# Graph network layer: edge messages, mean aggregation by destination, node update

A Trainium2 kernel in raw Bass, and a series of changes to it. Each change is traced through the code, then its result is given.

Edges are handled in blocks of 256, four blocks to a loop body. For each block GpSimd gathers source rows into `a_edge`, SP loads `b_win` and, for two blocks at a time, `rel`, and DVE builds `onehot_t`; PE then transposes and expands these into `bank[k % 2]`. ACT and DVE split the relu of that bank into high and low parts of `h1`, PE multiplies them by `w2` onto a bias that ACT's `put_b2` has copied into one of the four `H2` banks, and ACT and DVE split the result into `h2_hi` and `h2_lo`. In step k PE also forms the product of block k - `AHEAD` and sums block k - `BACK` through `onehot` into one of two `sums` banks, which DVE adds to `agg`. Counting semaphores order the engines, with extra counts for the last blocks, and after the loop the means feed the node update.

## The inputs

The reference program's inputs, by name, type and shape:

~~~text
x: float32 [6250, 128]
src: int32 [100000]
dst: int32 [100000]
L0_gnn_Wm1: float32 [256, 256]
L0_gnn_bm1: float32 [256]
L0_gnn_Wm2: float32 [256, 256]
L0_gnn_bm2: float32 [256]
L0_gnn_Wm3: float32 [256, 128]
L0_gnn_bm3: float32 [128]
L0_gnn_Wn1: float32 [256, 256]
L0_gnn_bn1: float32 [256]
L0_gnn_Wn2: float32 [256, 128]
L0_gnn_bn2: float32 [128]
~~~

## The kernel

This version passes the check below. Parts that the changes do not touch are left out, as marked.

~~~python
from contextlib import ExitStack
import numpy as np
import concourse.bass as bass
from concourse import mybir
F32 = mybir.dt.float32
F32R = mybir.dt.float32r
I32 = mybir.dt.int32
I16 = mybir.dt.int16
ALU = mybir.AluOpType
ACT = mybir.ActivationFunctionType
AX = mybir.AxisListType
P = 128
TB = 2
EB = TB * P
U = 4
R = 4
RB = 4
RC = 2
AHEAD = 2
BACK = 5
LAG = AHEAD + 1
XB = 7
XA = 5
SPAN = 64
STRIDE = 96
QUARTER = 32
EPS = 1e-5
WHY = "worked out from nodes' numbers"
def gnn_layer(nc, x, src, dst, Wm1, bm1, Wm2, bm2, Wm3, bm3, Wn1, bn1, Wn2, bn2, out):
    N, D = x.shape
    (E,) = src.shape
    H = Wm1.shape[1]
    KH = H // P
    NW = -(-N // P)
    NLAST = N - (NW - 1) * P
    NBE = -(-E // EB)
    NB = -(-NBE // U) * U
    GR = 4
    BG = NB // GR
    NI = NB // U
    PAD_DST = NW * P - 1
    GW = 4
    NG = -(-NW // GW)
    HC = H + 2
    NFE = (NW * P - 1) // SPAN
    assert D == P and H == 2 * P and BG <= P and NI >= 5 and BACK == U + 1 and NW >= 4 and NW * P > N
    assert NW % GW == 1
    assert NG >= 11 and NW <= 64 and NFE < 128 and U == R and U % RB == 0 and U == 2 * RC
    a_table = nc.dram_tensor("a_table", [NW * P, H], F32, kind="Internal").ap()
    b_table = nc.dram_tensor("b_table", [(NW * P + SPAN) * 2, H], F32, kind="Internal").ap()
    rel_dram = nc.dram_tensor("rel_dram", [NB, EB], I16, kind="Internal").ap()
    mm_dram = nc.dram_tensor("mm_dram", [NB, 2], I32, kind="Internal").ap()
    with ExitStack() as ctx:
        def sb(name, shape, dt):
            return ctx.enter_context(nc.sbuf_tensor(name, shape, dt))
        def sem(name):
            return ctx.enter_context(nc.semaphore(name))
        f_x = sb("f_x", [P, NW, D], F32)
        agg = sb("agg", [P, (NW + 1) * HC], F32)
        iota16 = sb("iota16", [P, TB, P], I16)
        node_half_i = sb("node_half_i", [P, NFE + 1], I32)
        node_half = sb("node_half", [P, NFE + 1], F32)
        first_node = sb("first_node", [P, NW], F32)
        from_quarter = sb("from_quarter", [P, P // QUARTER], F32)
        to_quarter = sb("to_quarter", [P, P // QUARTER], F32)
        src_idx = sb("src_idx", [P, NB * TB], I32)
        dst_col = sb("dst_col", [P, NB * TB], F32)
        words_sp = sb("words_sp", [1, NB], I32)
        words_act = sb("words_act", [1, NB + 2 * U], I32)
        words_pe = sb("words_pe", [1, NB + 2 * U], I32)
        words_dve = sb("words_dve", [1, NB + 2 * U], I32)
        flags_act = sb("flags_act", [1, NI], I32)
        w2 = sb("w2", [P, 2, KH, H], F32R)
        b2_bc = sb("b2_bc", [P, TB, H], F32)
        b3_rows = sb("b3_rows", [P, H], F32R)
        bn2_rows = sb("bn2_rows", [P, D], F32R)
        wc = sb("wc", [P, 2, KH, H], F32R)
        wn2 = sb("wn2", [P, KH, D], F32)
        bn1_col = sb("bn1_col", [P, KH], F32)
        ones2 = sb("ones2", [P, P], F32R)
        ident = sb("ident", [P, P], F32)
        a_edge = sb("a_edge", [P, R * TB, H], F32)
        rel = sb("rel", [P, RC, 2 * EB], I16)
        b_win = sb("b_win", [P, RB, H], F32R)
        b_far = sb("b_far", [P, H], F32R)
        onehot_t = sb("onehot_t", [P, 3, EB], F32R)
        onehot = sb("onehot", [P, U + 1, TB, P], F32R)
        h1 = sb("h1", [P, U, 2, KH * EB], F32R)
        h2_hi = sb("h2_hi", [P, U, TB, HC], F32R)
        h2_lo = sb("h2_lo", [P, U, TB, H], F32R)
        FAR = 2
        FURTHER = U
        WORK = 11910
        work = sb("work", [P, WORK], F32)
        bank = [ctx.enter_context(nc.psum_tensor(f"bank{i}", [P, 512], F32)) for i in range(4)]
        sums = ctx.enter_context(nc.psum_tensor("sums", [P, 1024], F32))
        bank += [sums[:, 0:512], sums[:, 512:1024]]
        bank += [ctx.enter_context(nc.psum_tensor(f"bank{i}", [P, 512], F32)) for i in range(6, 8)]
        SUM = 4
        H2 = (2, 3, 6, 7)
        wab = h1[:, 0, :, :]
        b1_bc = rel[:, :, :].rearrange("p c e -> p (c e)").bitcast(F32)[:, 0:H]
# ... lines 103 to 106 left out
        x_parts += [[b_win[:, 2 * a:2 * a + 2, :] for a in range(2)]]
        assert XB == len(x_parts)
        wna = onehot_t[:, 0:2, :]
        class Carve:
            def __init__(self, region, limit):
                self.region, self.at, self.limit = region, 0, limit
# ... lines 113 to 172 left out
        F_ROW, F_UPD = 5, 4
        F_HID = ((2, 3), (6, 7))
# ... lines 175 to 224 left out
        s_hxa = sem("s_hx_copied")
        s_bz = sem("s_b_end_stored")
        s_zero = sem("s_agg_zeroed")
        s_g = [sem(f"s_gathered{k}") for k in range(R)]
        s_rc = [sem(f"s_rel_loaded{c}") for c in range(RC)]
        s_bw = [sem(f"s_b_win_loaded{c}") for c in range(RB)]
        s_bf = sem("s_b_far_loaded")
        s_ot = [sem(f"s_onehot_t_made{k}") for k in range(U)]
        s_otf = sem("s_far_onehot_t_made")
        s_ex = sem("s_expanded")
        s_exf = sem("s_far_expanded")
        s_h1h = sem("s_h1_hi")
        s_h1l = [sem(f"s_h1_lo{k}") for k in range(U)]
        s_w2 = sem("s_last_h2_product")
        s_bits = sem("s_banks_written")
        s_sz = sem("s_sum_bank_zeroed")
        s_h2h = sem("s_h2_hi")
        s_h2l = [sem(f"s_h2_lo{k}") for k in range(U)]
        s_ohm = sem("s_further_onehot_made")
        s_mask = sem("s_quarter_masks")
        s_wrap = sem("s_edges_wrapped")
        s_sg = sem("s_last_segments_summed")
        s_sgm = sem("s_further_segments_summed")
        s_add = sem("s_sums_added")
        s_fw = sem("s_wn2_loaded")
        s_xr = [sem(f"s_x_again_loaded{k}") for k in range(3)]
        s_f1 = sem("s_count_clamped")
        s_f2 = sem("s_count_inverted")
        s_fm = sem("s_mean")
        s_fmt = sem("s_mean_transposed")
        s_fc = sem("s_features_copied")
        s_fse = sem("s_hx_in_bank")
        s_flo = sem("s_features_lo")
        s_fnb = sem("s_shift_made")
# ... lines 259 to 271 left out
        def size(g):
            return min(GW, NW - g * GW) if 0 <= g < NG else 0
        def node_rows(table, g, each=1):
            n = size(g)
            return table[g * GW * P * each:(g * GW + n) * P * each, :].rearrange("(p n) c -> p (n c)", n=n * each)
        def columns(at, n):
            return at if n == GW else at[:, 0, 0:n * P]
        def in_pairs(at, n):
            return at[:, 0:n * P].rearrange("p (q c) -> p q c", q=2) if n == GW else at[:, 0:n * P]
        def x_part(g, a):
            return columns(x_parts[g % XB][a], size(g))
        def x_part_of(g, a, w):
            return x_parts[g % XB][a][:, w // 2, w % 2 * P:(w % 2 + 1) * P]
        def b_groups(g):
            return [NG - 2, NG - 1] if g == NG else [g - 1] if 1 <= g < NG - 1 else []
        TWICE = (XA, XA + 3)
        def x_groups(g):
            done = max(g - XA, 0) + sum(XA <= t < g for t in TWICE)
            return list(range(done, NG if g == NG else min(done + 1 + (g in TWICE), NG))) if g >= XA else []
        X_LAST = [NG - 1, NG - 2, NG - 3]
        assert x_groups(NG) == sorted(X_LAST) and all(g >= XB + x for x in range(NG - 3) for g in (XB + x,)
                                                      if x not in x_groups(g))
        X_ORDER = [k for k in range(NG - 3)] + X_LAST
        def x_banks(k):
            return (2, 3) if k == NG - 2 else (6, 7)
        def x_nth(k):
            return X_ORDER.index(k) + 1
        BOTH = (NG - 4) // 3 * 3
        def b_at(g):
            return g % 3 if g < BOTH else (g - BOTH) % 2
        def b_uses(k, g):
            return sum(b_at(j) == k for j in range(g))
        def by_nodes(at, g, w):
            n = size(g)
            return at[:, 0:n * P].rearrange("p (w j a) -> p j a w", w=n, j=n)[:, w, :, :] if n == GW \
                else at[:, 0:P]
        def pair(g, q):
            return 2 * g + q + 1
        def f_hid(g, h):
            at = g * GW * HC + h * size(g) * P
            return agg[:, at:at + size(g) * P]
        def by_dve(g):
            return g >= NG - 4
        def f_y(g):
            return hx[0][:, g * GW * P:(g * GW + size(g)) * P]
        def f_out(g):
            return hx[1][:, g * GW * P:(g * GW + size(g)) * P].rearrange("p (w d) -> p w d", d=D)
        def bodies(e, body):
            body(0)
            body(1)
            with nc.Fori(2, NI - 1, engines=bass.OrderedEngineSet([e.engine]), head_slot={e.engine: 0}) as i:
                body(i)
            body(NI - 1)
        def there(i, k):
            return not isinstance(i, int) or 0 <= U * i + k < NBE
        def among_last(i, k, n):
            return isinstance(i, int) and U * i + k >= NBE - n
        def nth_last(i, k, n):
            return U * i + k - (NBE - n) + 1
        def steps(i, back=BACK):
            return range(U + back) if isinstance(i, int) and i == NI - 1 else range(U)
        def words_of(i, back=BACK):
            return -(-len(steps(i, back)) // U) * U
        def nth(i, k, each=1):
            return i * each + k // U * each + each
        def load_words(e, words, first, n, top):
            return nc.values_load_multi_w_load_instructions(
                words[0:1, bass.ds(first, n)], engines=[e.engine], min_val=0, max_val=top,
                skip_runtime_bounds_check_because=WHY)[1]
        def within(v, low, top):
            return nc.s_assert_within(v, low, top, skip_runtime_bounds_check_because=WHY)
        ACT_TOP = PAD_DST + 2**13 * NFE
        PE_TOP = NFE + 128 * (NW - 1) + 2**13
        DVE_TOP = 255 + 256 + 512 * NFE + 2**16 * (NW - 1) + 2**22
# ... lines 346 to 356 left out
        NPAIR = pair(NG - 1, (size(NG - 1) + 1) // 2 - 1)
        block = ctx.enter_context(nc.Block())
        @block.sync
        def _(sp):
            def load_x(g):
                if g < NG - 1:
                    sp.dma_start(f_x[:, g * GW:(g + 1) * GW, :].rearrange("p n d -> p (n d)"), node_rows(x, g)
                                 ).then_inc(s_x[g], 16)
                else:
                    sp.wait_ge(s_xz, 1)
                    sp.dma_start(f_x[0:NLAST, NW - 1, :], x[N - NLAST:N, :]).then_inc(s_x[g], 16)
            load_x(0)
            sp.dma_start(w_stage[:, 0:2 * H].rearrange("p (k h) -> p k h", k=2),
# ... lines 370 to 390 left out
            for t in range(TB):
                sp.dma_start(b2_bc[:, t, :], bm2.partition_broadcast(P)).then_inc(s_b2, 16)
            sp.dma_start(w3[:, :, :], Wm3.rearrange("(k p) d -> p k d", p=P)).then_inc(s_w3, 16)
            for k in range(2):
# ... lines 395 to 399 left out
            def last_pair(g):
                return pair(g, (size(g) + 1) // 2 - 1)
# ... lines 402 to 429 left out
                sp.wait_ge(s_bs[k], 16 * b_uses(k, NG))
            sp.wait_ge(s_rw, 11)
            def body(i):
                first = load_words(sp, words_sp, i * U, U, PAD_DST)
                for k in range(U):
                    if there(i, k - RB):
                        sp.wait_ge(s_ex, i * U + (k - RB + (2 if k % 2 == 0 else 1)))
                    if k % 2 == 0:
                        sp.dma_start(rel[:, k // 2, :].rearrange("p (b e) -> p b e", b=2),
                                     rel_dram[bass.ds(i * U + k, 2), :].partition_broadcast(P)
                                     ).then_inc(s_rc[k // 2], 16)
                    if there(i, k):
                        if not isinstance(i, int) or i > 0:
                            sp.wait_ge(s_g[k % R], nth(i, k, 16 * TB))
                        sp.dma_start(b_win[:, k % RB, :].bitcast(F32),
                                     b_table[bass.ds(first[k] * 2, P), :]).then_inc(s_bw[k % RB], 16)
            bodies(sp, body)
            def load_x_again(g):
                if g < NG - 1:
                    sp.dma_start(x_res[:, g % 3, :, :].rearrange("p n d -> p (n d)"), node_rows(x, g)
                                 ).then_inc(s_xr[g % 3], 16)
                else:
                    sp.dma_start(x_res[0:NLAST, g % 3, 0, :], x[N - NLAST:N, :]).then_inc(s_xr[g % 3], 16)
            for g in range(3):
                load_x_again(g)
            for g in range(NG):
# ... lines 456 to 459 left out
                if g < NG - 1:
                    sp.dma_start(node_rows(out, g), f_out(g).rearrange("p n d -> p (n d)")).then_inc(s_fst[g % 2], 16)
                else:
                    sp.dma_start(out[N - NLAST:N, :], f_out(g)[0:NLAST, 0, :]).then_inc(s_fst[g % 2], 16)
            for k in range(2):
                sp.wait_ge(s_fst[k], 16 * ((NG + 1 - k) // 2))
        @block.gpsimd
        def _(pool):
# ... lines 468 to 472 left out
            pool.memset(edges_in[:, (2 * GR - 1) * EB:2 * GR * EB], 0).then_inc(s_pad, 1)
            pool.memset(f_x[:, NW - 1, :], 0.0).then_inc(s_xz, 1)
            pool.memset(ones2[:, :].bitcast(F32), 0.0).then_inc(s_zeros, 1)
            for rows in (b3_rows, bn2_rows):
# ... lines 477 to 480 left out
            pool.iota(node_half_i[:, :], pattern=[[P, NFE + 1]], base=0, channel_multiplier=1,
                      allow_small_or_imprecise_dtypes=True).then_inc(s_const, 1)
            pool.iota(first_node[:, :], pattern=[[P, NW]], base=0, channel_multiplier=0,
                      allow_small_or_imprecise_dtypes=True).then_inc(s_const, 1)
            pool.iota(iota16[:, :, :], pattern=[[0, TB], [1, P]], base=0, channel_multiplier=0,
                      allow_small_or_imprecise_dtypes=True).then_inc(s_const, 1)
            pool.memset(zeros[:, :], 0.0).then_inc(s_const, 1)
# ... lines 488 to 512 left out
            for k in range(2):
                pool.wait_ge(s_as[k], 16 * ((NG + 1 - k) // 2))
            pool.wait_ge(s_bs[2], 16 * b_uses(2, NG))
            pool.wait_ge(s_ec, GR)
            for b in range(NBE):
                if b >= R:
                    pool.wait_ge(s_ex, b - R + 1)
                for t in range(TB):
                    pool.indirect_dma_start(a_edge[:, b % R * TB + t, :], None, a_table,
                                            bass.IndirectOffsetOnAxis(ap=src_idx[:, b * TB + t:b * TB + t + 1],
                                                                      axis=0)
                                            ).then_inc(s_g[b % R], 16)
            pool.wait_ge(s_w2, LAG)
            for k in range(2):
                pool.memset(f_row[k].bitcast(F32), 0.0).then_inc(s_frz, 1)
        @block.scalar
        def _(act):
            act.wait_ge(s_w, 16)
            act.copy(wab[:, 0, :], w_stage[:, 0:2 * H]).then_inc(s_hi, 1)
            def edge_columns(n, col):
                for g in range(GR):
                    act.wait_ge(s_et, n * GR + g // 2 * 2 + 2)
                    act.copy(col[:, g * BG * TB:(g + 1) * BG * TB].rearrange("p (b t) -> p t b", t=TB),
                             bank[6 + g // 2][:, g % 2 * TB * BG:(g % 2 + 1) * TB * BG]
                             .rearrange("p (t b) -> p t b", t=TB)).then_inc(s_ec, 1)
            def b_hi(k):
                n = size(k)
                for q in range((n + 1) // 2):
                    m = min(n - 2 * q, 2)
                    act.wait_ge(s_pb, pair(k, q))
                    if q == 0 and b_uses(b_at(k), k):
                        act.wait_ge(s_bs[b_at(k)], 16 * b_uses(b_at(k), k))
                    if q == 0 and k == 2:
                        act.wait_ge(s_efs, 1)
                        act.wait_ge(s_efd, 1)
                        act.wait_ge(s_wrap, 1)
                    act.copy(b_out[b_at(k)][:, 2 * q:2 * q + m, 0, :],
                             bank[4 + q][:, 0:m * H].rearrange("p (w h) -> p w h", h=H)).then_inc(s_bh, 1)
            def copy_hx(k):
                n = size(k)
                act.wait_ge(s_hx, x_nth(k))
                for h, to in enumerate((hx[0], hx_more)):
                    act.activation(to[:, k * GW * P:(k * GW + n) * P], bank[x_banks(k)[h]][:, 0:n * P],
                                   ACT.Identity, bias=bn1_col[:, h:h + 1]).then_inc(s_hxa, 1)
            for g in range(NG + 1):
                n = size(g)
                if n:
                    act.wait_ge(s_xt, g + 1)
                    if g >= XB:
                        act.wait_ge(s_hx, g - XB + 1)
                    act.copy(x_part(g, 0), in_pairs(bank[g % 2], n)).then_inc(s_xh, 1)
                if g == 3:
                    act.wait_ge(s_wn, 16)
                    act.copy(wna[:, 0, :], wn1[:, 0, :]).then_inc(s_hi, 1)
                if g == 4:
                    edge_columns(0, src_idx)
                if g == 5:
                    act.wait_ge(s_w2in, 16)
                    act.copy(w2[:, 0, :, :].rearrange("p k h -> p (k h)"), w_stage[:, 2 * H:4 * H]
                             ).then_inc(s_hi, 1)
                    act.wait_ge(s_rows, 16)
                    act.copy(rows_hi[0:2, :].bitcast(F32R), rows_in[0:2, :]).then_inc(s_hi, 1)
                    act.wait_ge(s_bn1, 16 * KH)
                if g == 7:
# ... lines 577 to 589 left out
            act.wait_ge(s_fl, 1)
            more = act.alloc_register("far_rows_act")
            act.reg_mov(more, 1)
            def load_far(word):
                with act.If(word > 2**13 - 1):
                    with act.Fori(1, within(word >> 13, 1, NFE) + 1) as j:
                        act.wait_ge(s_exf, more)
                        act.reg_add(more, more, 1)
                        node = within((word & (2**13 - 1)) + j * SPAN, 0, NW * P)
                        act.dma_start(b_far[:, :].bitcast(F32), b_table[bass.ds(node * 2, P), :]
                                      ).then_inc(s_bf, 16)
            def put_b2(k):
                act.copy(bank[H2[k % U]][:, :], b2_bc[:, :, :].rearrange("p t h -> p (t h)"))
            def body(i):
                if isinstance(i, int) and i == 0:
                    load_far(load_words(act, words_act, 0, 1, ACT_TOP)[0])
                far = load_words(act, flags_act, i, 1, NFE)[0]
                for k in steps(i):
                    if there(i, k):
                        if isinstance(i, int) and U * i + k < LAG:
                            put_b2(k)
                        act.wait_ge(s_ex, i * U + (k + 1))
                        act.activation(h1[:, k % U, 0, :], bank[k % 2][:, :], ACT.Relu).then_inc(s_h1h, 1)
                        if there(i, k - U):
                            act.wait_ge(s_h2l[k % U], nth(i, k - U))
                        if not isinstance(i, int) or U * i + k >= LAG:
                            put_b2(k)
                    if there(i, k - LAG):
                        if among_last(i, k - LAG, LAG):
                            act.wait_ge(s_w2, nth_last(i, k - LAG, LAG))
                        act.activation(h2_hi[:, (k - LAG) % U, :, 0:H],
                                       bank[H2[(k - LAG) % U]][:, :].rearrange("p (t h) -> p t h", t=TB),
                                       ACT.Relu).then_inc(s_h2h, 1)
                    if there(i, k) and there(i, k + 1):
                        with act.If(far > 0):
                            load_far(load_words(act, words_act, i * U + (k + 1), 1, ACT_TOP)[0])
            bodies(act, body)
            def put_hx(g):
                for h in range(KH):
                    act.copy(bank[F_HID[g % 2][h]][:, 0:size(g) * P],
                             hx[h][:, g * GW * P:(g * GW + size(g)) * P]).then_inc(s_fse, 1)
            act.wait_ge(s_hxa, 2 * NG)
            act.wait_ge(s_fm, 1)
            put_hx(0)
            for g in range(NG + 4):
                n = size(g)
                if n:
# ... lines 637 to 639 left out
                    for h in range(KH):
                        act.copy(f_feat[:, g % 2, h, 0:n * P], bank[h][:, 0:n * P]).then_inc(s_fc, 1)
                    if g == 0:
                        act.wait_ge(s_frz, 2)
                    act.copy(f_row[g % 2][0:2, 0:n * P], bank[F_ROW][0:2, 0:n * P]).then_inc(s_fr, 1)
                n = size(g - 1)
                if n:
# ... lines 647 to 666 left out
        def _(dve):
# ... lines 668 to 670 left out
            def make_bn2_rows():
                dve.wait_ge(s_const, 8)
                dve.wait_ge(s_hi, 4)
                dve.tensor_tensor(rows_lo[0:2, :], rows_in[0:2, :], rows_hi[0:2, :], ALU.subtract
                                  ).then_inc(s_lo, 1)
                dve.wait_ge(s_lo, 1)
                dve.tensor_scalar(rows_hi[0:2, :], rows_hi[0:2, :], ident[0:2, 0:1], None, ALU.mult
                                  ).then_inc(s_lo, 1)
                dve.wait_ge(s_lo, 2)
                dve.scalar_tensor_tensor(bn2_rows[0:2, :], rows_lo[0:2, :], ident[0:2, 1:2], rows_hi[0:2, :],
                                         ALU.mult, ALU.add).then_inc(s_split, 1)
            def half_nodes():
                dve.tensor_single_scalar(node_half_i[:, :], node_half_i[:, :], 1, ALU.arith_shift_right
                                         ).then_inc(s_half, 1)
                dve.wait_ge(s_half, 1)
                dve.tensor_copy(node_half[:, :], node_half_i[:, :]).then_inc(s_half, 1)
            def split_w2():
                dve.wait_ge(s_hi, 3)
                dve.tensor_tensor(w2[:, 1, :, :].rearrange("p k h -> p (k h)"), w_stage[:, 2 * H:4 * H],
                                  w2[:, 0, :, :].rearrange("p k h -> p (k h)").bitcast(F32), ALU.subtract
                                  ).then_inc(s_w2s, 1)
            dst_f = edges_f[0:BG, 0:GR, :]
            def first_and_last():
                dve.wait_ge(s_efd, 1)
                dve.tensor_single_scalar(dst_place[0:BG, :, :].rearrange("p g e -> p (g e)"),
                                         edges_in[0:BG, 0:GR * EB], P - 1, ALU.bitwise_and).then_inc(s_wrap, 1)
                for n, op in enumerate((ALU.min, ALU.max)):
                    dve.tensor_reduce(minmax[0:BG, n:2 * GR:2], dst_f, AX.X, op).then_inc(s_mm, 1)
# ... lines 699 to 727 left out
            def copy_w3_t():
                dve.wait_ge(s_w3t, 1)
                dve.tensor_copy(w3_t[:, :], bank[0][:, 0:KH * P]).then_inc(s_w3c, 1)
# ... lines 731 to 772 left out
            def whole_words():
# ... lines 774 to 780 left out
                dve.scalar_tensor_tensor(row_end[0:1, :], row_step[0:1, :], 0.0, row_cross[0:1, :],
                                         ALU.not_equal, ALU.max).then_inc(s_wz, 1)
                dve.tensor_tensor(words_pe[0:1, 0:NB], words_pe[0:1, 0:NB], far, ALU.add).then_inc(s_wz, 1)
                dve.scalar_tensor_tensor(words_dve[0:1, 0:NB], row_far[0:1, 1:1 + NB], 512.0,
                                         words_dve[0:1, 0:NB], ALU.mult, ALU.add).then_inc(s_wz, 1)
                dve.wait_ge(s_wz, 12)
                dve.tensor_tensor(row_half[0:1, :], row_end[0:1, :], row_cross[0:1, :], ALU.is_gt).then_inc(s_wz, 1)
# ... lines 788 to 795 left out
            def flags_of_bodies():
                dve.tensor_reduce(flags_act[0:1, :], row_far[0:1, 1:1 + NB].rearrange("p (b u) -> p b u", u=U), AX.X,
                                  ALU.max).then_inc(s_fl, 1)
            for g in range(NG + 1):
# ... lines 800 to 827 left out
                for q in range((n + 1) // 2):
                    m = min(n - 2 * q, 2)
                    dve.wait_ge(s_pa, pair(k, q))
                    if k == 0 and q == 0:
                        dve.wait_ge(s_b1, 16)
                    if k >= 2 and q == 0:
                        dve.wait_ge(s_as[k % 2], k // 2 * 16)
                    dve.tensor_tensor(a_out[:, k % 2, 2 * q:2 * q + m, :],
# ... lines 836 to 863 left out
            dve.reg_mov(far_t, 1)
            dve.reg_mov(more, 1)
            dve.reg_mov(own, 0)
            dve.reg_mov(other, 512)
            dve.reg_mov(added, 1)
            left = dve.alloc_register("range_left_dve")
            dve.reg_mov(left, 0)
            def make_onehot_t(i, k):
                at = k % 2 * EB
                if k % 2 == 0:
                    dve.wait_ge(s_rc[k // 2 % RC], nth(i, k, 16))
                dve.wait_ge(s_bw[k % RB], nth(i, k, 16))
                if isinstance(i, int) and U * i + k < U:
                    dve.wait_ge(s_g[k % R], nth(i, k, 16 * TB))
                dve.tensor_scalar(onehot_t[:, k % 2, :], rel[:, k // 2 % RC, at:at + EB],
                                  node_half[:, 0:1], None, ALU.is_equal).then_inc(s_ot[k % U], 1)
            def make_far_onehot_t(k, j):
                dve.wait_ge(s_exf, far_t)
                dve.reg_add(far_t, far_t, 1)
                at = k % 2 * EB
                dve.tensor_scalar(onehot_t[:, FAR, :], rel[:, k // 2 % RC, at:at + EB],
                                  node_half[:, bass.ds(j, 1)], None, ALU.is_equal).then_inc(s_otf, 1)
            def far_onehots_t(k, word):
                with dve.Fori(1, within((word >> 9) & 127, 1, NFE) + 1) as j:
                    make_far_onehot_t(k, j)
            def make_onehot(slot, i, k, w):
                return dve.scalar_tensor_tensor(
                    onehot[:, slot, :, :], iota16[:, :, :], first_node[:, bass.ds(w, 1)],
                    dst_col[:, bass.ds(i * (U * TB) + k * TB, TB)].unsqueeze(2).to_broadcast([P, TB, P]),
                    ALU.add, ALU.is_equal)
            def make_further_onehot(i, k, j):
                dve.wait_ge(s_sgm, more)
                dve.reg_add(more, more, 1)
                make_onehot(FURTHER, i, k, j).then_inc(s_ohm, 1)
            def bank_at(which):
                return sums[:, bass.ds(within(dve.snap(which), 0, 512), HC)]
            def half_of(which, start, j, half):
                quarter = within(start & 3, 0, 3)
                w = within((start >> 2) + j, 0, NW - 1)
                mask = (from_quarter, to_quarter)[half]
                return agg[:, bass.ds((w + half) * HC, HC)], bank_at(which), mask[:, bass.ds(quarter, 1)]
            def add_half(in_agg, at, mask):
                return dve.scalar_tensor_tensor(in_agg, at, mask, in_agg, ALU.mult, ALU.add)
            def end_range(i, k, word):
                start = word & 255
                dve.reg_mov(left, start)
                first = half_of(own, start, 0, 0)
                if among_last(i, k, BACK + 1):
                    dve.wait_ge(s_sg, nth_last(i, k, BACK + 1))
                dve.wait_ge(s_add, added)
                add_half(*first)
                further = (word >> 16) & 63
                with dve.If(further > 0):
                    add_half(*half_of(own, start, 0, 1)).then_inc(s_add, 1)
                    dve.reg_add(added, added, 1)
                    with dve.Fori(1, within(further, 1, NW - 1) + 1) as j:
                        make_further_onehot(i, k, j)
                        halves = [half_of(other, start, j, half) for half in range(2)]
# ... lines 922 to 929 left out
            def end_second_half():
                add_half(*half_of(other, within(dve.snap(left), 0, 255), 0, 1)).then_inc(s_add, 1)
                dve.reg_add(added, added, 1)
            dve.nop().then_inc(s_add, 1)
            def body(i):
                words = load_words(dve, words_dve, i * U, words_of(i, BACK + 2), DVE_TOP)
                if isinstance(i, int) and i == 0:
                    make_onehot_t(0, 0)
                    make_onehot_t(0, 1)
                    word = load_words(dve, words_act, 0, 1, ACT_TOP)[0]
                    with dve.If(word > 2**13 - 1):
                        with dve.Fori(1, within(word >> 13, 1, NFE) + 1) as j:
                            make_far_onehot_t(0, j)
                for k in steps(i, BACK + 2):
                    word = words[k]
                    if there(i, k):
                        dve.wait_ge(s_h1h, i * U + (k + 1))
                        dve.scalar_tensor_tensor(h1[:, k % U, 1, :], bank[k % 2][:, :], 0.0,
                                                 h1[:, k % U, 0, :].bitcast(F32), ALU.max, ALU.subtract
                                                 ).then_inc(s_h1l[k % U], 1)
                        if there(i, k + 2):
                            make_onehot_t(i, k + 2)
                    if there(i, k - LAG):
                        j = (k - LAG) % U
                        make_onehot(j, i, k - LAG, 0)
                        dve.wait_ge(s_h2h, i * U + (k - LAG + 1))
                        dve.scalar_tensor_tensor(h2_lo[:, j, :, :],
                                                 bank[H2[j]][:, :].rearrange("p (t h) -> p t h", t=TB),
                                                 0.0, h2_hi[:, j, :, 0:H].bitcast(F32),
                                                 ALU.max, ALU.subtract).then_inc(s_h2l[j], 1)
                    with dve.If(word > 2**8 - 1):
                        if there(i, k - BACK - 2):
                            with dve.If(word > 2**22 - 1):
                                end_second_half()
                        if there(i, k - BACK - 1):
                            with dve.If((word & 2**8) > 0):
                                end_range(i, k - BACK - 1, word)
                        if there(i, k) and there(i, k + 1):
                            with dve.If((word & (127 * 2**9)) > 0):
                                far_onehots_t(k + 1, word)
            bodies(dve, body)
            dve.wait_ge(s_add, added)
            agg3 = agg[:, :].rearrange("p (w c) -> p w c", c=HC)
            def reciprocal_counts(g):
                n, k = size(g), g % 2
                dve.tensor_scalar(f_cnt[:, k, 0:n], agg3[:, g * GW:g * GW + n, H:H + 1]
                                  .rearrange("p w o -> p (w o)"), 1.0, None, ALU.max).then_inc(s_f1, 1)
                dve.wait_ge(s_f1, g + 1)
                dve.reciprocal(f_rec[:, k, 0:n], f_cnt[:, k, 0:n]).then_inc(s_f2, 1)
            def means(g):
                n, k = size(g), g % 2
                for j in range(n):
                    dve.tensor_scalar(f_mean[:, k, j, :], agg[:, (g * GW + j) * HC:(g * GW + j + 1) * HC],
                                      f_rec[:, k, j:j + 1], None, ALU.mult).then_inc(s_fm, 1)
# ... lines 984 to 1034 left out
        def _(pe):
            pe.wait_ge(s_const, 1)
            def edge_transposes(n):
                for g in range(GR):
                    for t in range(TB):
                        rows = edges_f[0:BG, GR + g, :] if n == 0 else rel_win[0:BG, g, :]
                        at = (g % 2 * TB + t) * BG
                        ins = pe.transpose(bank[6 + g // 2][:, at:at + BG], rows[:, t * P:(t + 1) * P],
                                           ident[0:BG, 0:BG])
                    ins.then_inc(s_et, 1)
            def products(to, k, q, c):
                m = min(size(k) - 2 * q, 2)
                for w in range(m):
                    for n_, (xp, a) in enumerate(((0, 0), (0, 1), (1, 0))):
                        ins = pe.matmul(to[:, w * H:(w + 1) * H], x_part_of(k, xp, 2 * q + w),
                                        wab[:, a, c * H:(c + 1) * H], start=(w == 0 and n_ == 0), stop=(n_ == 2),
                                        skip_group_check=True)
                return ins
# ... lines 1053 to 1143 left out
            def expand(rows, hot, k):
                for h in range(KH):
                    ins = pe.matmul(bank[k % 2][:, h * EB:(h + 1) * EB], rows[:, h * P:(h + 1) * P], hot,
                                    start=False, stop=True, skip_group_check=True)
                return ins
            def expand_far(k):
                pe.reg_add(far_e, far_e, 1)
                pe.wait_ge(s_otf, far_e)
                pe.reg_add(far_b, far_b, 16)
                pe.wait_ge(s_bf, far_b)
                expand(b_far[:, :], onehot_t[:, FAR, :], k).then_inc(s_exf, 1)
            def bank_at(which):
                return sums[:, bass.ds(within(pe.snap(which), 0, 512), 512)]
            def first_sum(to, slot, k, start):
                return pe.matmul(to[:, 0:HC], onehot[:, slot, 0, :], h2_hi[:, k % U, 0, :], start=start,
                                 stop=False, skip_group_check=True)
            def other_sums(to, slot, k):
                pe.matmul(to[:, 0:H], onehot[:, slot, 0, :], h2_lo[:, k % U, 0, :], start=False, stop=False,
                          skip_group_check=True)
                pe.matmul(to[:, 0:HC], onehot[:, slot, 1, :], h2_hi[:, k % U, 1, :], start=False, stop=False,
                          skip_group_check=True)
                return pe.matmul(to[:, 0:H], onehot[:, slot, 1, :], h2_lo[:, k % U, 1, :], start=False, stop=True,
                                 skip_group_check=True)
            def sum_further(k):
                pe.reg_add(more, more, 1)
                pe.reg_add(ended, ended, 1)
                pe.wait_ge(s_ohm, more)
                first_sum(bank_at(other), FURTHER, k, True)
                other_sums(bank_at(other), FURTHER, k).then_inc(s_sgm, 1)
            def sum_all_further(k, word):
                further = (word >> 7) & 63
                with pe.If(further > 0):
                    with pe.Fori(1, within(further, 1, NW - 1) + 1):
                        sum_further(k)
                    pe.reg_add(settled, ended, 1)
                    pe.wait_ge(s_add, settled)
            def begin_range(k):
                pe.wait_ge(s_add, ended)
                pe.reg_add(ended, ended, 1)
                pe.reg_mov(own, other)
                pe.reg_sub(other, both, own)
                first_sum(bank_at(own), k % U, k, True)
            def body(i):
                words = load_words(pe, words_pe, i * U, words_of(i, BACK + 1), PE_TOP)
                for k in steps(i, BACK + 1):
                    word = words[k]
                    if there(i, k):
                        pe.wait_ge(s_ot[k % U], nth(i, k))
                        for t in range(TB):
                            for h in range(KH):
                                ins = pe.matmul(bank[k % 2][:, h * EB + t * P:h * EB + (t + 1) * P],
                                                a_edge[:, k % R * TB + t, h * P:(h + 1) * P], ident[:, :],
                                                start=(t == 0 and h == 0), stop=False, is_transpose=True,
                                                skip_group_check=True)
                        spans = word & 127
                        with pe.If(spans > 0):
                            with pe.Fori(1, within(spans, 1, NFE) + 1):
                                expand_far(k)
                        expand(b_win[:, k % RB, :], onehot_t[:, k % 2, :], k).then_inc(s_ex, 1)
                    if there(i, k - BACK):
                        if isinstance(i, int) and U * i + k == BACK:
                            pe.wait_ge(s_sz, 1)
                        pe.wait_ge(s_h2l[(k - BACK) % U], nth(i, k - BACK))
                        if there(i, k - BACK - 1):
                            with pe.If(word > 2**13 - 1):
                                sum_all_further(k - BACK - 1, word)
                                begin_range(k - BACK)
                            with pe.If(word < 2**13):
                                first_sum(bank_at(own), (k - BACK) % U, k - BACK, False)
                        else:
                            first_sum(bank_at(own), (k - BACK) % U, k - BACK, False)
                        ins = other_sums(bank_at(own), (k - BACK) % U, k - BACK)
                        if among_last(i, k - BACK, BACK + 1):
                            ins.then_inc(s_sg, 1)
                    elif there(i, k - BACK - 1):
                        sum_all_further(k - BACK - 1, word)
                    if there(i, k - AHEAD):
                        j = (k - AHEAD) % U
                        pe.wait_ge(s_h1l[j], nth(i, k - AHEAD))
                        for t in range(TB):
                            to = bank[H2[j]][:, t * H:(t + 1) * H]
                            for a, b in ((0, 0), (0, 1), (1, 0)):
                                for h in range(KH):
                                    ins = pe.matmul(to, h1[:, j, a, h * EB + t * P:h * EB + (t + 1) * P],
                                                    w2[:, b, h, :], start=False, stop=(a == 1 and h == KH - 1),
                                                    skip_group_check=True)
                        if among_last(i, k - AHEAD, LAG):
                            ins.then_inc(s_w2, 1)
            bodies(pe, body)
            pe.wait_ge(s_fw, 16)
            for g in range(NG + 2):
# ... lines 1235 to 1247 left out
                if n:
# ... lines 1249 to 1251 left out
                    for h in range(KH):
# ... lines 1253 to 1255 left out
                        for c in range(KH):
                            for n_, (a, feat) in enumerate(((0, f_feat), (1, f_feat), (0, f_feat_lo))):
                                ins = pe.matmul(to, wc[:, a, c, h * P:(h + 1) * P], feat[:, j, c, 0:n], start=False,
                                                stop=(c == KH - 1 and n_ == 2), skip_group_check=True)
                    ins.then_inc(s_fh, 1)
                n = size(g - 2)
# ... lines 1262 to 1273 left out
_INS = ["x", "src", "dst"] + ["L0_gnn_" + n for n in
                              ("Wm1", "bm1", "Wm2", "bm2", "Wm3", "bm3", "Wn1", "bn1", "Wn2", "bn2")]
def kernel(**inputs):
# ... lines 1277 to 1281 left out
    for name in _INS:
        a = np.ascontiguousarray(inputs[name])
        arrays[f"in_{name}"] = a
        args.append(nc.dram_tensor(f"in_{name}", a.shape, mybir.dt.from_np(a.dtype), kind="ExternalInput").ap())
    shape = inputs["x"].shape
    args.append(nc.dram_tensor("out_0", shape, F32, kind="ExternalOutput").ap())
# ... lines 1288 to 1291 left out
~~~

## The check

Each version is built for the chip and then run in the instruction-level simulator with its race detector on. The run must end, and the outputs must be finite and agree with the reference within bounds. A version can fail by a data race (a PSUM bank conflict among them), a semaphore race, a deadlock, NaN or inf, wrong values, a read of memory that it has not written, or a refusal by the build. The simulator fills memory that was never written with NaN and refuses most reads of bytes that still belong to an earlier tile.

## Change 1, to the kernel above

~~~diff
--- before.py
+++ after.py
@@ -439,8 +439,6 @@
                                      rel_dram[bass.ds(i * U + k, 2), :].partition_broadcast(P)
                                      ).then_inc(s_rc[k // 2], 16)
                     if there(i, k):
-                        if not isinstance(i, int) or i > 0:
-                            sp.wait_ge(s_g[k % R], nth(i, k, 16 * TB))
                         sp.dma_start(b_win[:, k % RB, :].bitcast(F32),
                                      b_table[bass.ds(first[k] * 2, P), :]).then_inc(s_bw[k % RB], 16)
             bodies(sp, body)
@@ -873,8 +871,7 @@
                 if k % 2 == 0:
                     dve.wait_ge(s_rc[k // 2 % RC], nth(i, k, 16))
                 dve.wait_ge(s_bw[k % RB], nth(i, k, 16))
-                if isinstance(i, int) and U * i + k < U:
-                    dve.wait_ge(s_g[k % R], nth(i, k, 16 * TB))
+                dve.wait_ge(s_g[k % R], nth(i, k, 16 * TB))
                 dve.tensor_scalar(onehot_t[:, k % 2, :], rel[:, k // 2 % RC, at:at + EB],
                                   node_half[:, 0:1], None, ALU.is_equal).then_inc(s_ot[k % U], 1)
             def make_far_onehot_t(k, j):
@@ -947,8 +944,6 @@
                         dve.scalar_tensor_tensor(h1[:, k % U, 1, :], bank[k % 2][:, :], 0.0,
                                                  h1[:, k % U, 0, :].bitcast(F32), ALU.max, ALU.subtract
                                                  ).then_inc(s_h1l[k % U], 1)
-                        if there(i, k + 2):
-                            make_onehot_t(i, k + 2)
                     if there(i, k - LAG):
                         j = (k - LAG) % U
                         make_onehot(j, i, k - LAG, 0)
@@ -957,6 +952,8 @@
                                                  bank[H2[j]][:, :].rearrange("p (t h) -> p t h", t=TB),
                                                  0.0, h2_hi[:, j, :, 0:H].bitcast(F32),
                                                  ALU.max, ALU.subtract).then_inc(s_h2l[j], 1)
+                    if there(i, k + 2):
+                        make_onehot_t(i, k + 2)
                     with dve.If(word > 2**8 - 1):
                         if there(i, k - BACK - 2):
                             with dve.If(word > 2**22 - 1):
@@ -1203,7 +1200,8 @@
                     if there(i, k - BACK):
                         if isinstance(i, int) and U * i + k == BACK:
                             pe.wait_ge(s_sz, 1)
-                        pe.wait_ge(s_h2l[(k - BACK) % U], nth(i, k - BACK))
+                        if not there(i, k):
+                            pe.wait_ge(s_h2l[(k - BACK) % U], nth(i, k - BACK))
                         if there(i, k - BACK - 1):
                             with pe.If(word > 2**13 - 1):
                                 sum_all_further(k - BACK - 1, word)
@@ -1219,7 +1217,8 @@
                         sum_all_further(k - BACK - 1, word)
                     if there(i, k - AHEAD):
                         j = (k - AHEAD) % U
-                        pe.wait_ge(s_h1l[j], nth(i, k - AHEAD))
+                        if not there(i, k):
+                            pe.wait_ge(s_h1l[j], nth(i, k - AHEAD))
                         for t in range(TB):
                             to = bank[H2[j]][:, t * H:(t + 1) * H]
                             for a, b in ((0, 0), (0, 1), (1, 0)):
~~~

The change moves the `s_g` wait from SP into `make_onehot_t` for every block, makes the next `onehot_t` after `h2_lo`, and drops PE's `s_h1l` and `s_h2l` waits except in the tail. Two things are to be checked: whether `s_ot[k % U]` implies that `h1`, `h2_lo` and the `put_b2` bias PE uses are written, and whether both `a_edge` gathers land before PE's transposes.

In DVE's step for block n - 2, `make_onehot_t(i, k + 2)` now stands behind the low part of `h1` of n - 2 and `h2_lo` of n - 5, the blocks PE uses in step n. That `h2_lo` waited for `s_h2h` of n - 5, which ACT raises in its step n - 2 after `put_b2`. Blocks 0 to 2 get their bias before the activation that raises `s_h1h`. The Trainium skill's page "TensorE: Matmul & The Clock Gate" calls ACT and DVE strict FIFO, so `s_ot[k % U]` covers all three. In the tail `s_h2l` of NBE - 5 and NBE - 4 is still awaited, and lies behind `put_b2` of NBE - 2 and NBE - 1.

A block's two gathers add 16 each to `s_g[b % R]`, and `nth(i, k, 16 * TB)` asks for 32 per use of the slot. The slot's next gathers wait for `s_ex` of this block, so they cannot fill the count early. DVE waits before raising `s_ot`, and the transposes wait for `s_ot`, so both gathers have landed.

Verdict: it passes the check.

Result: the version passed the check.

## Change 2, on top of change 1

~~~diff
--- before.py
+++ after.py
@@ -17,7 +17,7 @@
 RB = 4
 RC = 2
 AHEAD = 2
-BACK = 5
+BACK = 6
 LAG = AHEAD + 1
 XB = 7
 XA = 5
@@ -43,7 +43,7 @@
     NG = -(-NW // GW)
     HC = H + 2
     NFE = (NW * P - 1) // SPAN
-    assert D == P and H == 2 * P and BG <= P and NI >= 5 and BACK == U + 1 and NW >= 4 and NW * P > N
+    assert D == P and H == 2 * P and BG <= P and NI >= 5 and BACK == U + 2 and NW >= 4 and NW * P > N
     assert NW % GW == 1
     assert NG >= 11 and NW <= 64 and NFE < 128 and U == R and U % RB == 0 and U == 2 * RC
     a_table = nc.dram_tensor("a_table", [NW * P, H], F32, kind="Internal").ap()
@@ -234,6 +234,7 @@
         s_ex = sem("s_expanded")
         s_exf = sem("s_far_expanded")
         s_h1h = sem("s_h1_hi")
+        s_bias = sem("s_bias_in_bank")
         s_h1l = [sem(f"s_h1_lo{k}") for k in range(U)]
         s_w2 = sem("s_last_h2_product")
         s_bits = sem("s_banks_written")
@@ -597,7 +598,7 @@
                         act.dma_start(b_far[:, :].bitcast(F32), b_table[bass.ds(node * 2, P), :]
                                       ).then_inc(s_bf, 16)
             def put_b2(k):
-                act.copy(bank[H2[k % U]][:, :], b2_bc[:, :, :].rearrange("p t h -> p (t h)"))
+                act.copy(bank[H2[k % U]][:, :], b2_bc[:, :, :].rearrange("p t h -> p (t h)")).then_inc(s_bias, 1)
             def body(i):
                 if isinstance(i, int) and i == 0:
                     load_far(load_words(act, words_act, 0, 1, ACT_TOP)[0])
@@ -944,6 +945,9 @@
                         dve.scalar_tensor_tensor(h1[:, k % U, 1, :], bank[k % 2][:, :], 0.0,
                                                  h1[:, k % U, 0, :].bitcast(F32), ALU.max, ALU.subtract
                                                  ).then_inc(s_h1l[k % U], 1)
+                        if there(i, k + 2):
+                            dve.wait_ge(s_bias, i * U + (k + 1))
+                            make_onehot_t(i, k + 2)
                     if there(i, k - LAG):
                         j = (k - LAG) % U
                         make_onehot(j, i, k - LAG, 0)
@@ -952,8 +956,6 @@
                                                  bank[H2[j]][:, :].rearrange("p (t h) -> p t h", t=TB),
                                                  0.0, h2_hi[:, j, :, 0:H].bitcast(F32),
                                                  ALU.max, ALU.subtract).then_inc(s_h2l[j], 1)
-                    if there(i, k + 2):
-                        make_onehot_t(i, k + 2)
                     with dve.If(word > 2**8 - 1):
                         if there(i, k - BACK - 2):
                             with dve.If(word > 2**22 - 1):
@@ -1219,6 +1221,7 @@
                         j = (k - AHEAD) % U
                         if not there(i, k):
                             pe.wait_ge(s_h1l[j], nth(i, k - AHEAD))
+                            pe.wait_ge(s_bias, U * i + (k - AHEAD + 1))
                         for t in range(TB):
                             to = bank[H2[j]][:, t * H:(t + 1) * H]
                             for a, b in ((0, 0), (0, 1), (1, 0)):
~~~

The change raises `BACK` to 6, moves `make_onehot_t` ahead of the `h2_lo` work, and adds a semaphore `s_bias`, counted by `put_b2` and awaited by DVE and PE. Two things are to be checked: whether each bank of `H2` holds its bias before PE's product adds to it, and whether PE has finished reading an `onehot` slot, tail included, before `make_onehot` rewrites it.

`put_b2` adds one to `s_bias` per block. DVE's step k waits for `i * U + (k + 1)` before `make_onehot_t(i, k + 2)`, and PE's step k + 2 waits for that `s_ot` before its product of block k. In the tail PE waits for `s_bias` itself. Every bias precedes its product.

Slot `(k - LAG) % U` of `onehot` held block k - 7, which PE with `BACK` = 6 reads in step k - 1, after that step's `s_ex`. While `there(i, k)` holds, DVE has waited for `s_h1h` of block k, hence for the following `s_ex`, and matmuls complete in program order. Step NBE has no such wait: DVE is ordered behind the expansion of NBE - 1 but not behind the sums of NBE - 7, which follow it on PE. `s_h2h` is awaited only after `make_onehot`. So DVE rewrites the slot while `other_sums` may still read it, a data race.

From step 7 on, `sum_all_further` of k - 7 also reads `h2` slots rewritten for k - 3, but only under `further > 0`; the tail fault needs no special edges.

Verdict: it fails with a data race.

Result: the version failed with a data race.

~~~text
RaceCondition: Single-core race (core 0)
WRITE(onehot) without proper synchronization with prior op READ(onehot) which is PE instruction #8983, but this WRITE is only synchronized with PE instructions through #8981.
Prior Instruction I-9553 :  PE Matmult out=[dt.float32@sums_set:R[PE_tmp_9551][[1024, 128], [1, 256]]] in=[dt.float32r@h2_lo_set:[[2048, 128], [1, 256]], dt.float32r@onehot_set:[[1280, 128], [1, 128]]] start_tensor_calc=False stop_tensor_calc=False tile_size=(128, 128) tile_position=(0, 0) 
[cut]
~~~

## Change 3, on top of change 1

~~~diff
--- before.py
+++ after.py
@@ -17,7 +17,7 @@
 RB = 4
 RC = 2
 AHEAD = 2
-BACK = 5
+BACK = 6
 LAG = AHEAD + 1
 XB = 7
 XA = 5
@@ -43,7 +43,7 @@
     NG = -(-NW // GW)
     HC = H + 2
     NFE = (NW * P - 1) // SPAN
-    assert D == P and H == 2 * P and BG <= P and NI >= 5 and BACK == U + 1 and NW >= 4 and NW * P > N
+    assert D == P and H == 2 * P and BG <= P and NI >= 5 and BACK == U + 2 and NW >= 4 and NW * P > N
     assert NW % GW == 1
     assert NG >= 11 and NW <= 64 and NFE < 128 and U == R and U % RB == 0 and U == 2 * RC
     a_table = nc.dram_tensor("a_table", [NW * P, H], F32, kind="Internal").ap()
@@ -944,6 +944,8 @@
                         dve.scalar_tensor_tensor(h1[:, k % U, 1, :], bank[k % 2][:, :], 0.0,
                                                  h1[:, k % U, 0, :].bitcast(F32), ALU.max, ALU.subtract
                                                  ).then_inc(s_h1l[k % U], 1)
+                        if there(i, k + 2):
+                            make_onehot_t(i, k + 2)
                     if there(i, k - LAG):
                         j = (k - LAG) % U
                         make_onehot(j, i, k - LAG, 0)
@@ -952,8 +954,6 @@
                                                  bank[H2[j]][:, :].rearrange("p (t h) -> p t h", t=TB),
                                                  0.0, h2_hi[:, j, :, 0:H].bitcast(F32),
                                                  ALU.max, ALU.subtract).then_inc(s_h2l[j], 1)
-                    if there(i, k + 2):
-                        make_onehot_t(i, k + 2)
                     with dve.If(word > 2**8 - 1):
                         if there(i, k - BACK - 2):
                             with dve.If(word > 2**22 - 1):
~~~

The change raises `BACK` to 6 and moves the `make_onehot_t` call ahead of the `make_onehot` and `h2_lo` work in the DVE step. Two things are to be checked: whether PE's waits still place `put_b2` of block `k - AHEAD` before the product into that bank of `H2`, and whether PE's sums have read an `onehot` slot before `make_onehot` rewrites it.

ACT calls `put_b2` ahead of the activation only for blocks below `LAG` = 3. Block 3 is the first whose bias follows the activation that raises `s_h1h`; its bank is `H2[3]`, bank 7, and PE's product comes in step 5. There PE waits only for `s_ot[1]`, unless block 5 has far spans: the `s_h1l` wait is under `not there(i, k)`, and with `BACK` = 6 step 5 has no sums. DVE raises that `s_ot` in step 3, after `s_h1h` of block 3 but now ahead of the `s_h2h` wait that lies behind `put_b2`. ACT's copy and PE's product can be in bank 7 together, which the Trainium skill's page "PSUM — Partial Sum Buffer" calls a collision.

Slot `(k - LAG) % U` of `onehot` held block k - 7, read by PE in step k - 1. Interior steps are covered by `s_h1h` of block k; step NBE has no such wait, a second fault, in the tail. From step 7 on, `sum_all_further` also meets rewritten `h2` slots under `further > 0`. Both come after step 5, so bank 7 is met first.

Verdict: it fails with a data race.

Result: the version failed with a data race.

~~~text
PsumBankConflict: PSUM bank conflict (core 0): PE WRITE(bank7) and the earlier Activation WRITE(bank7) both use PSUM bank 7, partitions 0-31, and nothing orders them: the earlier instruction is Activation instruction #84 and engine PE is only synchronized with Activation instructions through #83. Two engines may not access one 2048-byte PSUM bank within the same 32-partition quadrant at the same time, reads included and whether or not their bytes overlap (here partitions 0-127 on Activation and 0-127 on PE): the bank is one single-ported RAM per partition and the hardware does not arbitrate. On trn2 the NEFF runs to completion and NRT reports TRAINIUM_NC_ERROR_TYPE_PSUM_COLLISION (NRT_EXEC_COMPLETED_WITH_ERR, code 1004), a colliding read can return corrupted data and a colliding Activation or DVE write is mostly dropped; measured for every pairing of a PE write, an Activation read or write and a DVE read or write in one block, clean across quadrants and across banks. Order the two with a semaphore wait, or put them on different banks. (neuron-cc's scheduler fences such pairs, in a pass concourse does not run; Tile serializes the accesses to each PSUM bank.)
[cut]
~~~

## Change 4, on top of change 1

This one passes the check and is taken as given; later changes start from it.

~~~diff
--- before.py
+++ after.py
@@ -17,7 +17,7 @@
 RB = 4
 RC = 2
 AHEAD = 2
-BACK = 5
+BACK = 6
 LAG = AHEAD + 1
 XB = 7
 XA = 5
@@ -43,7 +43,7 @@
     NG = -(-NW // GW)
     HC = H + 2
     NFE = (NW * P - 1) // SPAN
-    assert D == P and H == 2 * P and BG <= P and NI >= 5 and BACK == U + 1 and NW >= 4 and NW * P > N
+    assert D == P and H == 2 * P and BG <= P and NI >= 5 and BACK == U + 2 and NW >= 4 and NW * P > N
     assert NW % GW == 1
     assert NG >= 11 and NW <= 64 and NFE < 128 and U == R and U % RB == 0 and U == 2 * RC
     a_table = nc.dram_tensor("a_table", [NW * P, H], F32, kind="Internal").ap()
@@ -234,6 +234,7 @@
         s_ex = sem("s_expanded")
         s_exf = sem("s_far_expanded")
         s_h1h = sem("s_h1_hi")
+        s_bias = sem("s_bias_in_bank")
         s_h1l = [sem(f"s_h1_lo{k}") for k in range(U)]
         s_w2 = sem("s_last_h2_product")
         s_bits = sem("s_banks_written")
@@ -597,7 +598,7 @@
                         act.dma_start(b_far[:, :].bitcast(F32), b_table[bass.ds(node * 2, P), :]
                                       ).then_inc(s_bf, 16)
             def put_b2(k):
-                act.copy(bank[H2[k % U]][:, :], b2_bc[:, :, :].rearrange("p t h -> p (t h)"))
+                act.copy(bank[H2[k % U]][:, :], b2_bc[:, :, :].rearrange("p t h -> p (t h)")).then_inc(s_bias, 1)
             def body(i):
                 if isinstance(i, int) and i == 0:
                     load_far(load_words(act, words_act, 0, 1, ACT_TOP)[0])
@@ -944,16 +945,19 @@
                         dve.scalar_tensor_tensor(h1[:, k % U, 1, :], bank[k % 2][:, :], 0.0,
                                                  h1[:, k % U, 0, :].bitcast(F32), ALU.max, ALU.subtract
                                                  ).then_inc(s_h1l[k % U], 1)
+                        if there(i, k + 2):
+                            dve.wait_ge(s_bias, i * U + (k + 1))
+                            make_onehot_t(i, k + 2)
                     if there(i, k - LAG):
                         j = (k - LAG) % U
+                        if not there(i, k):
+                            dve.wait_ge(s_sg, nth_last(i, k - LAG - U, BACK + 1))
                         make_onehot(j, i, k - LAG, 0)
                         dve.wait_ge(s_h2h, i * U + (k - LAG + 1))
                         dve.scalar_tensor_tensor(h2_lo[:, j, :, :],
                                                  bank[H2[j]][:, :].rearrange("p (t h) -> p t h", t=TB),
                                                  0.0, h2_hi[:, j, :, 0:H].bitcast(F32),
                                                  ALU.max, ALU.subtract).then_inc(s_h2l[j], 1)
-                    if there(i, k + 2):
-                        make_onehot_t(i, k + 2)
                     with dve.If(word > 2**8 - 1):
                         if there(i, k - BACK - 2):
                             with dve.If(word > 2**22 - 1):
@@ -1219,6 +1223,7 @@
                         j = (k - AHEAD) % U
                         if not there(i, k):
                             pe.wait_ge(s_h1l[j], nth(i, k - AHEAD))
+                            pe.wait_ge(s_bias, U * i + (k - AHEAD + 1))
                         for t in range(TB):
                             to = bank[H2[j]][:, t * H:(t + 1) * H]
                             for a, b in ((0, 0), (0, 1), (1, 0)):
~~~

## Change 5, on top of change 4

~~~diff
--- before.py
+++ after.py
@@ -1223,7 +1223,6 @@
                         j = (k - AHEAD) % U
                         if not there(i, k):
                             pe.wait_ge(s_h1l[j], nth(i, k - AHEAD))
-                            pe.wait_ge(s_bias, U * i + (k - AHEAD + 1))
                         for t in range(TB):
                             to = bank[H2[j]][:, t * H:(t + 1) * H]
                             for a, b in ((0, 0), (0, 1), (1, 0)):
~~~

The change removes PE's `s_bias` wait from the steps in which `there(i, k)` is false, leaving the `s_h1l` wait there. Two things are to be checked: whether the remaining waits place `put_b2` of the final blocks before their products into the banks of `H2`, and whether in the other steps `s_ot[k % U]` carries DVE's `s_bias` wait for block `k - AHEAD`.

In step NBE + 1, where `there(i, k)` is false, PE multiplies block NBE - 1 into `bank[H2[(NBE - 1) % U]]`. Its `s_h1l` wait leads back to `s_h1h`, which ACT raises before `put_b2` of that block. Its `s_h2l` wait concerns NBE - 5, whose `s_h2h` ACT raises in step NBE - 2, one `put_b2` too early. DVE waits for `s_bias` only where `there(i, k + 2)` holds, so last for NBE - 3. The `s_add` wait of `begin_range` runs only where a range begins. ACT's bias copy and PE's product are unordered in one bank, a data race.

Block NBE - 2 loses its direct wait too.

In the other steps DVE's step k - 2 waits for `s_bias` of block k - `AHEAD` before `make_onehot_t` raises `s_ot[k % U]`, and PE waits for that first. Those products follow their bias; the final one does not.

Verdict: it fails with a data race.

Result: the version failed with a data race.

~~~text
PsumBankConflict: PSUM bank conflict (core 0): PE WRITE(bank6) and the earlier Activation WRITE(bank6) both use PSUM bank 6, partitions 0-31, and nothing orders them: the earlier instruction is Activation instruction #1245 and engine PE is only synchronized with Activation instructions through #1244. Two engines may not access one 2048-byte PSUM bank within the same 32-partition quadrant at the same time, reads included and whether or not their bytes overlap (here partitions 0-127 on Activation and 0-127 on PE): the bank is one single-ported RAM per partition and the hardware does not arbitrate. On trn2 the NEFF runs to completion and NRT reports TRAINIUM_NC_ERROR_TYPE_PSUM_COLLISION (NRT_EXEC_COMPLETED_WITH_ERR, code 1004), a colliding read can return corrupted data and a colliding Activation or DVE write is mostly dropped; measured for every pairing of a PE write, an Activation read or write and a DVE read or write in one block, clean across quadrants and across banks. Order the two with a semaphore wait, or put them on different banks. (neuron-cc's scheduler fences such pairs, in a pass concourse does not run; Tile serializes the accesses to each PSUM bank.)
[cut]
~~~
